# A change to a kernel

A Trainium2 kernel in Tile for eight cores. Each change is traced through the code before it is run; then its result is given, and at the end why.

## The reference

~~~python
import numpy as np
import jax
import jax.numpy as jnp
def _softmax(x, axis=-1):
    return jax.nn.softmax(x, axis=axis)
def _gelu(x):
    return jax.nn.gelu(x, approximate=True)
def _silu(x):
    return jax.nn.silu(x)
def _sigmoid(x):
    return jax.nn.sigmoid(x)
def _layernorm(x, axis=-1, eps=1e-05):
    m = jnp.mean(x, axis=axis, keepdims=True)
    v = jnp.var(x, axis=axis, keepdims=True)
    return (x - m) / jnp.sqrt(v + eps)
def _scatter_add(tgt, idx, src, axis=0):
    return tgt.at[idx].add(src)
def _segment_sum(src, seg, n):
    return jax.ops.segment_sum(src, seg, n)
kernel_name = 'mk_seq_preln_d1_jaxref_r8_5135a7'
def setup_float32(seed: int=0):
    np.random.seed(seed)
    _w = jnp.asarray
    def _L0_attn_setup():
        import math
        import jax, jax.numpy as jnp
        import numpy as np
        B, L, D_MODEL = (2, 256, 128)
        N_HEAD, HEAD_DIM = (16, 64)
        ATT_SCALE = 1.0
        key = jax.random.key(0)
        ks = jax.random.split(key, 6)
        HD = N_HEAD * HEAD_DIM
        def xavier(k, fan_in, fan_out):
            lim = math.sqrt(6.0 / (fan_in + fan_out))
            return jax.random.uniform(k, (fan_in, fan_out), jnp.float32, -lim, lim)
        return {'x': jax.random.normal(ks[0], (B, L, D_MODEL), jnp.float32), 'Wq': xavier(ks[1], D_MODEL, HD), 'bq': jnp.zeros((HD,), jnp.float32), 'Wk': xavier(ks[2], D_MODEL, HD), 'bk': jnp.zeros((HD,), jnp.float32), 'Wv': xavier(ks[3], D_MODEL, HD), 'bv': jnp.zeros((HD,), jnp.float32), 'Wo': xavier(ks[4], HD, D_MODEL), 'bo': jax.random.uniform(ks[5], (D_MODEL,), jnp.float32, -1.0 / math.sqrt(HD), 1.0 / math.sqrt(HD))}
    _L0_attn_in = _L0_attn_setup()
    def _L0_ffn_setup():
        import jax, jax.numpy as jnp
        import numpy as np
        BLOCK = 16
        _GRID = jnp.array([0.0, 0.5, 1.0, 1.5, 2.0, 3.0, 4.0, 6.0], dtype=jnp.float32)
        _MID = jnp.array([0.25, 0.75, 1.25, 1.75, 2.5, 3.5, 5.0], dtype=jnp.float32)
        def fp4_quant_dequant(x):
            shape = x.shape
            xb = x.reshape(shape[:-1] + (shape[-1] // BLOCK, BLOCK))
            scale = jnp.max(jnp.abs(xb), axis=-1, keepdims=True) / 6.0
            scale = jnp.maximum(scale, jnp.float32(1e-12))
            xn = xb / scale
            idx = jnp.searchsorted(_MID, jnp.abs(xn))
            q = _GRID[idx] * jnp.sign(xn) * scale
            return q.reshape(shape)
        def fp4_linear(x, w):
            xq = fp4_quant_dequant(x)
            wq = fp4_quant_dequant(w)
            return jnp.einsum('bsk,nk->bsn', xq, wq)
        key = jax.random.key(0)
        k1, k2, k3, k4 = jax.random.split(key, 4)
        H, I = (128, 352)
        x = jax.random.normal(k1, (4, 512, H), dtype=jnp.float32)
        w_gate = jax.random.normal(k2, (I, H), dtype=jnp.float32) * 0.02
        w_up = jax.random.normal(k3, (I, H), dtype=jnp.float32) * 0.02
        w_down = jax.random.normal(k4, (H, I), dtype=jnp.float32) * 0.02
        return {'x': x, 'w_gate': w_gate, 'w_up': w_up, 'w_down': w_down}
    _L0_ffn_in = _L0_ffn_setup()
    _d = {'L0_attn_x': _L0_attn_in['x'], 'L0_attn_Wq': _L0_attn_in['Wq'], 'L0_attn_bq': _L0_attn_in['bq'], 'L0_attn_Wk': _L0_attn_in['Wk'], 'L0_attn_bk': _L0_attn_in['bk'], 'L0_attn_Wv': _L0_attn_in['Wv'], 'L0_attn_bv': _L0_attn_in['bv'], 'L0_attn_Wo': _L0_attn_in['Wo'], 'L0_attn_bo': _L0_attn_in['bo'], 'L0_ffn_w_gate': _L0_ffn_in['w_gate'], 'L0_ffn_w_up': _L0_ffn_in['w_up'], 'L0_ffn_w_down': _L0_ffn_in['w_down']}
    _x0 = _d['L0_attn_x']
    _d['L0_attn_x'] = jax.random.normal(jax.random.fold_in(jax.random.key(0), 1), (32, 256, 128), dtype=_x0.dtype)
    del _x0
    return _d
def reference_float32(L0_attn_x, L0_attn_Wq, L0_attn_bq, L0_attn_Wk, L0_attn_bk, L0_attn_Wv, L0_attn_bv, L0_attn_Wo, L0_attn_bo, L0_ffn_w_gate, L0_ffn_w_up, L0_ffn_w_down):
    def _L0_attn_ref(x, Wq, bq, Wk, bk, Wv, bv, Wo, bo):
        import math
        import jax, jax.numpy as jnp
        import numpy as np
        B, L, D_MODEL = (2, 256, 128)
        N_HEAD, HEAD_DIM = (16, 64)
        ATT_SCALE = 1.0
        b, l, _ = x.shape
        q = (x @ Wq + bq).reshape(b, l, N_HEAD, HEAD_DIM)
        k = (x @ Wk + bk).reshape(b, l, N_HEAD, HEAD_DIM)
        v = (x @ Wv + bv).reshape(b, l, N_HEAD, HEAD_DIM)
        scale = 1.0 / math.sqrt(HEAD_DIM ** ATT_SCALE)
        scores = jnp.einsum('blhd,bmhd->bhlm', q, k) * scale
        attn = jnp.einsum('bhlm,bmhd->blhd', scores, v)
        out = attn.reshape(b, l, N_HEAD * HEAD_DIM) @ Wo + bo
        return out
    def _L0_ffn_ref(x, w_gate, w_up, w_down):
        import jax, jax.numpy as jnp
        import numpy as np
        BLOCK = 16
        _GRID = jnp.array([0.0, 0.5, 1.0, 1.5, 2.0, 3.0, 4.0, 6.0], dtype=jnp.float32)
        _MID = jnp.array([0.25, 0.75, 1.25, 1.75, 2.5, 3.5, 5.0], dtype=jnp.float32)
        def fp4_quant_dequant(x):
            shape = x.shape
            xb = x.reshape(shape[:-1] + (shape[-1] // BLOCK, BLOCK))
            scale = jnp.max(jnp.abs(xb), axis=-1, keepdims=True) / 6.0
            scale = jnp.maximum(scale, jnp.float32(1e-12))
            xn = xb / scale
            idx = jnp.searchsorted(_MID, jnp.abs(xn))
            q = _GRID[idx] * jnp.sign(xn) * scale
            return q.reshape(shape)
        def fp4_linear(x, w):
            xq = fp4_quant_dequant(x)
            wq = fp4_quant_dequant(w)
            return jnp.einsum('bsk,nk->bsn', xq, wq)
        gate = fp4_linear(x, w_gate)
        y = fp4_linear(x, w_up)
        h = jax.nn.silu(gate) * y
        return fp4_linear(h, w_down)
    x = L0_attn_x
    x = x + _L0_attn_ref(_layernorm(x, axis=-1), L0_attn_Wq, L0_attn_bq, L0_attn_Wk, L0_attn_bk, L0_attn_Wv, L0_attn_bv, L0_attn_Wo, L0_attn_bo)
    x = x + _L0_ffn_ref(_layernorm(x, axis=-1), L0_ffn_w_gate, L0_ffn_w_up, L0_ffn_w_down)
    return x
_drawn_inputs = setup_float32
def setup_float32(seed=0):
    import zlib
    import numpy as np
    out = dict(_drawn_inputs(seed))
    spreads = {'L0_attn_bq': (0.0, 0.1), 'L0_attn_bk': (0.0, 0.1), 'L0_attn_bv': (0.0, 0.1)}
    factors = {'L0_attn_bo': 8.0, 'L0_ffn_w_gate': 8.0, 'L0_ffn_w_up': 8.0, 'L0_ffn_w_down': 8.0}
    for name, (base, spread) in spreads.items():
        noise = np.random.default_rng([zlib.crc32(name.encode()), seed]).standard_normal(out[name].shape)
        drawn = base * np.exp(spread * noise) if base else spread * noise
        out[name] = jnp.asarray(drawn.astype(out[name].dtype))
    for name, factor in factors.items():
        out[name] = (out[name] * factor).astype(out[name].dtype)
    return out
def setup_inputs():
    return {k: jnp.asarray(v).astype(jnp.bfloat16) for k, v in setup_float32(0).items()}
def reference(**inputs):
    out = reference_float32(**{k: v.astype(jnp.float32) for k, v in inputs.items()})
    return jax.tree.map(lambda v: v.astype(jnp.bfloat16), out)
~~~

## The kernel

This version passes the check below. Parts that the changes do not touch are left out, as marked.

~~~python
import contextlib
from concourse import bass, mybir
from concourse.kernels.custom_comms.operand import get_peer_info
from concourse.libnrt import PhysicalAddress
from concourse.replica_groups import logical_to_physical_core_id
F32 = mybir.dt.float32
BF = mybir.dt.bfloat16
FP16 = mybir.dt.float16
U16 = mybir.dt.uint16
ALU = mybir.AluOpType
ACTF = mybir.ActivationFunctionType
AX = mybir.AxisListType
OFF = 1.0 / 16.0
EPS = 1e-5
NB = 4
WS = 16.0
D = 128
HD = 1024
I = 352
NBLK_I = I // 16
NSEND = 8
NSCYC = 0.46
LEAD = 9000.0
GROUPS = [(0, 0, 2), (1, 0, 2), (2, 0, 2), (3, 0, 1), (3, 1, 1)]
NLAST = 2
LAT = {"PE": 0, "DVE": 127, "ACT": 120, "POOL": 110, "SP": 0, "DMA": 0}
XLAT = 195
class Plan:
    def __init__(self):
        self.ops, self.writers, self.lead, self.vlead = [], {}, 0.0, None
    def op(self, eng, dur, fn, r=(), w=(), alloc=None, free=(), at=0):
        k = len(self.ops)
        lead = self.lead if self.vlead is None or eng == "PE" else self.vlead
        deps = sorted({d for key in r for d in self.writers[key]})
        for key in w:
            self.writers.setdefault(key, []).append(k)
        self.ops.append(dict(eng=eng, dur=dur, fn=fn, deps=deps, alloc=alloc, free=free, at=at, lead=lead))
# ... lines 38 to 87 left out
KCH = [(0, 128), (128, 128), (256, 96)]
def input_shard_spec():
    return {"L0_attn_x": (("core_a", "core_b", "hbm"), None, None)}
def kernel(tc, ins, outs):
    nc = tc.nc
    with contextlib.ExitStack() as stack:
        cp = stack.enter_context(tc.tile_pool(name="const", bufs=1))
        banks = [
            stack.enter_context(tc.tile_pool(name="ps%d" % i, bufs=1, space=bass.MemoryType.PSUM)) for i in range(8)
        ]
        every = [cp.tile([128, 7, 2 * D], BF, name="every%d" % b) for b in range(NB)]
# ... lines 99 to 101 left out
        stack.enter_context(tc.manual_schedule())
        body(tc, ins, outs, cp, banks, every, cc)
def body(tc, ins, outs, cp, banks, every, cc):
    nc = tc.nc
    out = outs[0]
    x_in = ins["L0_attn_x"]
    P = Plan()
    op = P.op
    T = {}
    def sb(key, shape, dt=F32):
        T[key] = cp.tile(shape, dt, name=key)
        return T[key]
    sil = cp.tile([128, 1], F32, name="sil")
    nc.vector.memset(sil[:], 0.0)
    nc.scalar.activation(sil[:], sil[:], ACTF.Silu)
    wz = cp.tile([128, 512], BF, name="wz")
    nc.vector.memset(wz[:], 0.0)
    ident = cp.tile([128, 128], F32, name="ident")
    nc.gpsimd.memset(ident[:], 0.0)
    nc.gpsimd.affine_select(
        out=ident[:], in_=ident[:], compare_op=ALU.not_equal, fill=1.0, base=0,
        pattern=[[-1, 128]], channel_multiplier=1,
    )
    cmat = cp.tile([128, 128], BF, name="cmat")
    nc.vector.tensor_scalar(out=cmat[:], in0=ident[:], scalar1=-1.0 / 128, scalar2=None, op0=ALU.add)
    identb = cp.tile([128, 128], BF, name="identb")
    nc.vector.tensor_copy(identb[:], ident[:])
    identh = cp.tile([128, 128], FP16, name="identh")
    nc.vector.tensor_copy(identh[:], ident[:])
    i8 = cp.tile([8, 8], BF, name="i8")
    nc.vector.tensor_scalar(
        out=i8[:], in0=ident[0:8, 0:8], scalar1=1.0 / (128 * OFF), scalar2=None, op0=ALU.mult
    )
    orow = cp.tile([1, 128], BF, name="orow")
    nc.vector.memset(orow[:], 1.0 / (128 * OFF))
    onesb = cp.tile([1, 128], BF, name="onesb")
    nc.vector.memset(onesb[:], 1.0)
    mhalf = cp.tile([128, 16], F32, name="mhalf")
    nc.gpsimd.memset(mhalf[:], -0.5)
    x_sb = cp.tile([128, NB, 2, D], BF, name="x_sb")
    wk = cp.tile([D, HD], BF, name="wk")
    wv = cp.tile([D, HD], BF, name="wv")
    wq = cp.tile([D, HD], BF, name="wq")
    wo = cp.tile([128, 8, D], BF, name="wo")
    brow = cp.tile([1, 2, HD], BF, name="brow")
    bq8 = cp.tile([8, D], BF, name="bq8")
    bo1 = cp.tile([1, D], BF, name="bo1")
    wgu = cp.tile([128, 6, D], BF, name="wgu")
    wd = cp.tile([D, I], BF, name="wd")
    xr = x_in.rearrange("b (p t) d -> p b t d", p=128)
    nc.sync.dma_start(out=x_sb[:], in_=xr)
    nc.scalar.dma_start(out=wk[:], in_=ins["L0_attn_Wk"][:, :])
    nc.sync.dma_start(out=brow[:, 0, :], in_=ins["L0_attn_bk"][None, :])
    nc.scalar.dma_start(out=wv[:], in_=ins["L0_attn_Wv"][:, :])
    nc.sync.dma_start(out=brow[:, 1, :], in_=ins["L0_attn_bv"][None, :])
    nc.scalar.dma_start(out=wo[:], in_=ins["L0_attn_Wo"].rearrange("(c p) o -> p c o", p=128))
    nc.sync.dma_start(out=wq[:], in_=ins["L0_attn_Wq"][:, :])
    bqv = ins["L0_attn_bq"].rearrange("(i a b e) -> i b a e", i=4, a=2, b=2)
    for i in range(4):
        nc.scalar.dma_start(out=bq8[2 * i : 2 * i + 2, :].rearrange("b (a e) -> b a e", a=2), in_=bqv[i])
    nc.sync.dma_start(out=bo1[:], in_=ins["L0_attn_bo"][None, :])
    for j, n in enumerate(("w_gate", "w_up")):
        w = ins["L0_ffn_" + n]
        nc.sync.dma_start(
            out=wgu[:, 3 * j : 3 * j + 2, :], in_=w[0:256, :].rearrange("(c p) d -> p c d", p=128)
        )
        nc.sync.dma_start(out=wgu[0:96, 3 * j + 2, :], in_=w[256:352, :])
    nc.sync.dma_start(out=wd[:], in_=ins["L0_ffn_w_down"][:, :])
    for c in (2, 5):
        nc.gpsimd.memset(wgu[96:128, c, :], 0.0)
    def bank(key, shape, dt=F32):
        def make(o):
            T[key] = banks[o["bank"]].tile(shape, dt, name="bank")
        return make
    def pe(cycles, fn, r, w, alloc=None, shape=None, dt=F32, free=()):
        if alloc:
            mk = bank(alloc, shape, dt)
            def run(o):
                mk(o)
                fn()
            op("PE", cycles * NSCYC, run, r, w, alloc=alloc, free=free)
        else:
            op("PE", cycles * NSCYC, lambda o: fn(), r, w, free=free)
    def act(dur, fn, r, w, free=()):
        op("ACT", dur, lambda o: fn(), r, w, free=free)
    def dve(dur, fn, r, w, free=()):
        op("DVE", dur, lambda o: fn(), r, w, free=free)
    def pool(dur, fn, r, w, free=()):
        op("POOL", dur, lambda o: fn(), r, w, free=free)
    for key, at in (
        ("x", 2750), ("wk", 3600), ("bk", 3650), ("wv", 4500), ("bv", 4550), ("wo", 5900), ("wq", 6700),
        ("bq", 6800), ("bo", 6900), ("wgu", 7600), ("wd", 7900), ("cm", 2200),
    ):
        op("DMA", 0, lambda o: None, w=(key,), at=at)
    def warm():
        w = T["warm"]
        for _ in range(8):
            nc.tensor.matmul(w[:], wz[:, 0:128], wz[:], start=True, stop=True)
    pe(7600, warm, (), ("warm",), alloc="warm", shape=[128, 512], free=("warm",))
    wkh = cp.tile([D, HD], FP16, name="wkh")
    wkl = cp.tile([D, HD], FP16, name="wkl")
    wvc = cp.tile([D, HD], F32, name="wvc")
    bqc = cp.tile([128, 8], F32, name="bqc")
    wqT = cp.tile([128, 8, D], F32, name="wqT")
    bob = cp.tile([128, D], F32, name="bob")
    def prep_wk(hf):
        sl = slice(hf * 512, hf * 512 + 512)
        k = "pwk%d" % hf
        def mm():
            nc.tensor.matmul(T[k][:], cmat[:], wk[:, sl], start=True, stop=False)
            nc.tensor.matmul(T[k][:], orow[:], brow[:, 0, sl], start=False, stop=True)
        pe(1024, mm, ("wk", "bk", "cm"), (k,), alloc=k, shape=[128, 512])
        act(478, lambda: nc.scalar.mul(wkh[:, sl], T[k][:], WS), (k,), ("wkh%d" % hf,))
        dve(
            602,
            lambda: nc.vector.scalar_tensor_tensor(
                out=wkl[:, sl], in0=T[k][:], scalar=WS, in1=wkh[:, sl], op0=ALU.mult, op1=ALU.subtract
            ),
            (k, "wkh%d" % hf), ("wkl%d" % hf,), free=(k,),
        )
    def prep_wv(hf):
        sl = slice(hf * 512, hf * 512 + 512)
        k = "pwv%d" % hf
        def mm():
            nc.tensor.matmul(T[k][:], cmat[:], wv[:, sl], start=True, stop=False)
            nc.tensor.matmul(T[k][:], orow[:], brow[:, 1, sl], start=False, stop=True)
        pe(1024, mm, ("wv", "bv", "cm"), (k,), alloc=k, shape=[128, 512])
        if hf == 0:
            act(478, lambda: nc.scalar.copy(wvc[:, sl], T[k][:]), (k,), ("wvc0",), free=(k,))
        else:
            dve(598, lambda: nc.vector.tensor_copy(wvc[:, sl], T[k][:]), (k,), ("wvc1",), free=(k,))
    def prep_wq():
        def mb():
            nc.tensor.matmul(T["pbq"][:], bq8[:], i8[:], start=True, stop=True)
        pe(64, mb, ("bq", "cm"), ("pbq",), alloc="pbq", shape=[128, 8])
        dve(73, lambda: nc.vector.tensor_copy(bqc[:], T["pbq"][:]), ("pbq",), ("bqc",), free=("pbq",))
        def half(hf):
            hs = slice(hf * 4, hf * 4 + 4)
            k = "pwq%d" % hf
            def mm():
                for c in range(4):
                    for a in range(2):
                        h = 4 * (hf * 2 + c // 2) + 2 * a + c % 2
                        nc.tensor.matmul(
                            T[k][a * 64 : a * 64 + 64, c, :], wq[:, h * 64 : h * 64 + 64], cmat[:],
                            start=True, stop=True,
                        )
            pe(512, mm, ("wq", "cm"), (k,), alloc=k, shape=[128, 4, D])
            dve(
                602,
                lambda: nc.vector.tensor_tensor(
                    out=wqT[:, hs, :], in0=T[k][:], in1=bqc[:, hs, None].broadcast_to([128, 4, D]), op=ALU.add
                ),
                (k, "bqc"), ("wqT%d" % hf,), free=(k,),
            )
        half(0)
        half(1)
    def prep_bo():
        pe(
            128, lambda: nc.tensor.matmul(T["pbo"][:], onesb[:], bo1[:], start=True, stop=True), ("bo", "cm"),
            ("pbo",), alloc="pbo", shape=[128, D],
        )
        act(158, lambda: nc.scalar.copy(bob[:], T["pbo"][:]), ("pbo",), ("bob",), free=("pbo",))
    wguT = cp.tile([128, 2, I], FP16, name="wguT")
    wdT = cp.tile([128, 3, D], BF, name="wdT")
    def quant_w(src, wt, nseg, nb, od, nm, perm):
        n = nb * 16
        mx = sb(nm + "mx", [128, nseg, nb])
        sc = sb(nm + "sc", [128, nseg, nb])
        rs = sb(nm + "rs", [128, nseg, nb])
        v = sb(nm + "v", [128, nseg, n])
        v2 = sb(nm + "v2", [128, nseg, n])
# ... lines 274 to 276 left out
        dve(
            69 + 1.05 * nseg * n,
            lambda: nc.vector.tensor_reduce(
                out=mx[:], in_=w4, axis=AX.X, op=ALU.max, apply_absolute_value=True
            ), (src,), (nm + "mx",),
        )
        dve(
            94,
            lambda: nc.vector.tensor_scalar(
                out=sc[:], in0=mx[:], scalar1=1.0 / 6, scalar2=1e-12, op0=ALU.mult, op1=ALU.max
            ), (nm + "mx",), (nm + "sc",),
        )
        dve(69 + 6.25 * nseg * nb, lambda: nc.vector.reciprocal(rs[:], sc[:]), (nm + "sc",), (nm + "r0",))
        dve(
            94,
            lambda: nc.vector.tensor_scalar(
                out=rs[:], in0=rs[:], scalar1=1.0 - 2.0**-14, scalar2=None, op0=ALU.mult
            ), (nm + "r0",), (nm + "rs",),
        )
        step = 3 if nseg > 1 else 1
        def seg(s0):
            s = slice(s0, s0 + step)
            z = nm + "s%d" % s0
            m = step * n
            v4 = lambda a: a[:, s].rearrange("p s (b j) -> p (s b) j", j=16)
# ... lines 302 to 335 left out
        for s0 in range(0, nseg, step):
            seg(s0)
    def prep_ffn_T():
        def gu(j):
            k = "pgT%d" % j
            def mm():
                for c, (s0, sz) in enumerate(KCH):
                    nc.tensor.transpose(T[k][:, s0 : s0 + sz], T["guq"][0:sz, 3 * j + c, :], identh[0:sz, 0:sz])
            pe(384, mm, ("guq%d" % (3 * j), "cm"), (k,), alloc=k, shape=[128, I], dt=FP16)
            act(
                344,
                lambda: nc.scalar.copy(
                    wguT[:, j, :].rearrange("p (j b) -> p b j", j=16), T[k][:].rearrange("p (b j) -> p b j", j=16)
                ), (k,), ("wguT",), free=(k,),
            )
        gu(0)
        gu(1)
        def mm():
            for c, (s0, sz) in enumerate(KCH):
                nc.tensor.transpose(T["pdT"][0:sz, c, :], T["dnq"][:, 0, s0 : s0 + sz], identb[:])
        pe(384, mm, ("dnq0", "cm"), ("pdT",), alloc="pdT", shape=[128, 3, D], dt=BF)
        def ev():
            nc.scalar.copy(wdT[:, 0:2, :], T["pdT"][:, 0:2, :])
            nc.scalar.copy(wdT[0:96, 2, :], T["pdT"][0:96, 2, :])
        act(422, ev, ("pdT",), ("wdT",), free=("pdT",))
    mv1 = cp.tile([128, NB * 2, 2], F32, name="mv1")
    st1 = cp.tile([128, NB * 2, 6], F32, name="st1")
    rstd1 = cp.tile([128, NB * 2], F32, name="rstd1")
    nb1 = cp.tile([128, NB * 2], F32, name="nb1")
    xs = x_sb[:].rearrange("p b t d -> p (b t) d")
    def ln1(b0, b1):
        sl = slice(b0 * 2, b1 * 2)
        n = (b1 - b0) * 2
        def stats():
            for i in range(b0 * 2, b1 * 2):
                nc.vector.bn_stats(out=st1[:, i, :], in_=xs[:, i, :])
            for i in range(b0 * 2, b1 * 2):
                nc.vector.bn_aggr(out=mv1[:, i, :], in_=st1[:, i, :])
        dve(277 * n, stats, ("x",), ("mv1%d" % b0,))
        def rs():
            nc.gpsimd.tensor_scalar(out=rstd1[:, sl], in0=mv1[:, sl, 1], scalar1=EPS, scalar2=None, op0=ALU.add)
            nc.gpsimd.tensor_tensor(out=rstd1[:, sl], in0=rstd1[:, sl], in1=mhalf[:, sl], op=ALU.pow)
        pool(630 + 160 * n, rs, ("mv1%d" % b0,), ("rstd1%d" % b0,))
        def nb():
            nc.vector.scalar_tensor_tensor(
                out=nb1[:, sl], in0=mv1[:, sl, 0], scalar=-1.0, in1=rstd1[:, sl], op0=ALU.mult, op1=ALU.mult
            )
            nc.vector.tensor_scalar(out=nb1[:, sl], in0=nb1[:, sl], scalar1=OFF, scalar2=None, op0=ALU.add)
        dve(280, nb, ("rstd1%d" % b0,), ["nb%d" % b for b in range(b0, b1)])
    def pre(b):
        B = str(b)
        xt = sb("xt" + B, [128, 2, D])
        xh = sb("xh" + B, [128, 2, D], FP16)
        xl = sb("xl" + B, [128, 2, D], FP16)
        xT = sb("xT" + B, [128, 4, D], FP16)
        gh = sb("gh" + B, [128, D], FP16)
        gl = sb("gl" + B, [128, D], FP16)
        for t in range(2):
            i = b * 2 + t
            act(
                387,
                lambda t=t, i=i: nc.scalar.activation(
                    xt[:, t, :], x_sb[:, b, t, :], ACTF.Identity, bias=nb1[:, i : i + 1], scale=rstd1[:, i : i + 1]
                ), ("nb" + B,), ("xt" + B,),
            )
        dve(202, lambda: nc.vector.tensor_copy(xh[:], xt[:]), ("xt" + B,), ("xh" + B,))
        el, vl, d = (dve, nc.vector, 335) if b == 0 else (pool, nc.gpsimd, 623)
        el(
            d, lambda: vl.tensor_tensor(out=xl[:], in0=xt[:], in1=xh[:], op=ALU.subtract), ("xt" + B, "xh" + B),
            ("xl" + B,),
        )
        def gram():
            n = 0
            for a, c in ((xh, xh), (xh, xl), (xl, xh)):
                for t in range(2):
                    nc.tensor.matmul(T["pG" + B][:], a[:, t, :], c[:, t, :], start=(n == 0), stop=(n == 5))
                    n += 1
        pe(768, gram, ("xh" + B, "xl" + B), ("pG" + B,), alloc="pG" + B, shape=[128, D])
        act(158, lambda: nc.scalar.copy(gh[:], T["pG" + B][:]), ("pG" + B,), ("gh" + B,))
        dve(
            202, lambda: nc.vector.tensor_tensor(out=gl[:], in0=T["pG" + B][:], in1=gh[:], op=ALU.subtract),
            ("pG" + B, "gh" + B), ("gl" + B,), free=("pG" + B,),
        )
        def tr():
            for t in range(2):
                nc.tensor.transpose(T["pX" + B][:, t, :], xh[:, t, :], identh[:])
                nc.tensor.transpose(T["pX" + B][:, 2 + t, :], xl[:, t, :], identh[:])
        pe(512, tr, ("xh" + B, "xl" + B, "cm"), ("pX" + B,), alloc="pX" + B, shape=[128, 4, D], dt=FP16)
        act(478, lambda: nc.scalar.copy(xT[:], T["pX" + B][:]), ("pX" + B,), ("xT" + B,), free=("pX" + B,))
        xb = sb("xb" + B, [128, 2, D])
        pool(
            623,
            lambda: nc.gpsimd.tensor_tensor(
                out=xb[:], in0=x_sb[:, b], in1=bob[:, None, :].broadcast_to([128, 2, D]), op=ALU.add
            ), ("bob", "x"), ("xb" + B,),
        )
    def attn(b):
        B = str(b)
        gh, gl = T["gh" + B], T["gl" + B]
        u = [sb("u%d_" % hf + B, [128, 512]) for hf in range(2)]
        z = [sb("z%d_" % hf + B, [128, 4, D]) for hf in range(2)]
        kvh = sb("kvh" + B, [128, 8, 64], FP16)
        kvl = sb("kvl" + B, [128, 8, 64], FP16)
        mh = sb("mh" + B, [128, D], FP16)
        ml = sb("ml" + B, [128, D], FP16)
        def stU(hf):
            k = "pU%d_" % hf + B
            sl = slice(hf * 512, hf * 512 + 512)
            def mm():
                nc.tensor.matmul(T[k][:], gh[:], wkh[:, sl], start=True, stop=False)
                nc.tensor.matmul(T[k][:], gh[:], wkl[:, sl], start=False, stop=False)
                nc.tensor.matmul(T[k][:], gl[:], wkh[:, sl], start=False, stop=True)
            pe(1536, mm, ("gh" + B, "gl" + B, "wkh%d" % hf, "wkl%d" % hf), (k,), alloc=k, shape=[128, 512])
            act(478, lambda: nc.scalar.mul(u[hf][:], T[k][:], 1.0 / WS), (k,), ("u%d_" % hf + B,), free=(k,))
        kK = "pK" + B
        def stK(hf):
            def mm():
                for i in range(8):
                    h = hf * 8 + i
                    r = (h % 2) * 64
                    nc.tensor.matmul(
                        T[kK][r : r + 64, h // 2, :], wvc[:, h * 64 : h * 64 + 64], u[hf][:, i * 64 : i * 64 + 64],
                        start=True, stop=True,
                    )
            r = ("u%d_" % hf + B, "wvc%d" % hf)
            if hf == 0:
                pe(1100, mm, r, (kK + "0",), alloc=kK, shape=[128, 8, 64])
            else:
                pe(1100, mm, r + (kK + "0",), (kK,))
        def stZ():
            k0, k1 = "pZ0" + B, "pZ1" + B
            op("PE", 0, lambda o: bank(k0, [128, 4, D])(o), ("kvh" + B,), (k0 + "a",), alloc=k0)
            def mm():
                zp = (T[k0], T[k1])
                for i in range(4):
                    for kv, st, sp in ((kvh, True, False), (kvl, False, True)):
                        for a in range(2):
                            for r in range(2):
                                h = 4 * i + 2 * a + r
                                rr = slice(r * 64, r * 64 + 64)
                                nc.tensor.matmul(
                                    zp[r][a * 64 : a * 64 + 64, i, :], kv[rr, h // 2, :], wo[rr, h // 2, :],
                                    start=st, stop=sp,
                                )
# ... lines 480 to 482 left out
        def stM(hf):
            k = "pM" + B
            def mm():
                for i in range(4):
                    nc.tensor.matmul(
                        T[k][:], wqT[:, 2 * i + hf, :], z[hf][:, i, :], start=(hf + i == 0), stop=(hf * 4 + i == 7)
                    )
            r = ("z%d_" % hf + B, "wqT0", "wqT1")
            if hf == 0:
                pe(2048, mm, r, (k + "0",), alloc=k, shape=[128, D])
            else:
                pe(2048, mm, r + (k + "0",), (k,))
        stU(0)
        stU(1)
        stK(0)
        stK(1)
        act(
            478, lambda: nc.scalar.mul(kvh[:], T[kK][:], 0.125), (kK,), ("kvh" + B,)
        )
        dve(
            602,
            lambda: nc.vector.scalar_tensor_tensor(
                out=kvl[:], in0=T[kK][:], scalar=0.125, in1=kvh[:], op0=ALU.mult, op1=ALU.subtract
            ), (kK, "kvh" + B), ("kvl" + B,), free=(kK,),
        )
        stZ()
        stM(0)
        stM(1)
        act(158, lambda: nc.scalar.copy(mh[:], T["pM" + B][:]), ("pM" + B,), ("mh" + B,))
        dve(
            202, lambda: nc.vector.tensor_tensor(out=ml[:], in0=T["pM" + B][:], in1=mh[:], op=ALU.subtract),
            ("pM" + B, "mh" + B), ("ml" + B,), free=("pM" + B,),
        )
    orr = out.rearrange("(r b) (p t) d -> b p r (t d)", r=8, p=128)
    def ffn(g, b, t0, nt, last):
        B, G = str(b), "_%d" % g
        ts = slice(t0, t0 + nt)
        xT, mh, ml, xb = T["xT" + B], T["mh" + B], T["ml" + B], T["xb" + B]
        el, vl = (dve, nc.vector) if last else (pool, nc.gpsimd)
        epool = lambda n: (69 + 1.05 * n) if last else (60 + 2.2 * n)
        W = nt * D
        x2 = sb("x2" + G, [128, nt, D])
        def mmA():
            for t in range(nt):
                o = T["pA" + G][:, t, :]
                nc.tensor.matmul(o, xT[:, t0 + t, :], mh[:], start=True, stop=False)
                nc.tensor.matmul(o, xT[:, 2 + t0 + t, :], mh[:], start=False, stop=False)
                nc.tensor.matmul(o, xT[:, t0 + t, :], ml[:], start=False, stop=True)
        pe(384 * nt, mmA, ("xT" + B, "mh" + B, "ml" + B), ("pA" + G,), alloc="pA" + G, shape=[128, nt, D])
        dve(
            69 + 1.05 * W,
            lambda: nc.vector.tensor_tensor(out=x2[:], in0=T["pA" + G][:], in1=xb[:, ts], op=ALU.add),
            ("pA" + G, "xb" + B), ("x2" + G,), free=("pA" + G,),
        )
        st2 = sb("st2" + G, [128, nt, 6])
        mv2 = sb("mv2" + G, [128, nt, 2])
        def stats():
            for t in range(nt):
                nc.vector.bn_stats(out=st2[:, t, :], in_=x2[:, t, :])
            for t in range(nt):
                nc.vector.bn_aggr(out=mv2[:, t, :], in_=st2[:, t, :])
        dve(277 * nt + 60, stats, ("x2" + G,), ("mv2" + G,))
        rstd2 = sb("rstd2" + G, [128, nt])
        def rst():
            nc.gpsimd.tensor_scalar(out=rstd2[:], in0=mv2[:, :, 1], scalar1=EPS, scalar2=None, op0=ALU.add)
            nc.gpsimd.tensor_tensor(out=rstd2[:], in0=rstd2[:], in1=mhalf[:, 0:nt], op=ALU.pow)
        pool(630 + 160 * nt, rst, ("mv2" + G,), ("rstd2" + G,))
        xc = sb("xc" + G, [128, nt, D])
        dve(
            69 + 1.05 * W,
            lambda: nc.vector.tensor_tensor(
                out=xc[:], in0=x2[:], in1=mv2[:, :, 0:1].broadcast_to([128, nt, D]), op=ALU.subtract
            ), ("mv2" + G,), ("xc" + G,),
        )
        nb = nt * 8
        f4 = lambda a: a[:].rearrange("p t (b j) -> p (t b) j", j=16)
        fb = lambda a: a[:].rearrange("p t b -> p (t b)")
        bb = lambda a: fb(a)[:, :, None].broadcast_to([128, nb, 16])
        mx = sb("mx" + G, [128, nt, 8])
        dve(
            69 + 1.05 * W,
            lambda: nc.vector.tensor_reduce(out=fb(mx), in_=f4(xc), axis=AX.X, op=ALU.max, apply_absolute_value=True),
            ("xc" + G,), ("mx" + G,),
        )
        rbc = rstd2[:, :, None].broadcast_to([128, nt, 8])
        s0 = sb("s0" + G, [128, nt, 8])
        sc = sb("sc" + G, [128, nt, 8])
        r0 = sb("r0" + G, [128, nt, 8])
        rs = sb("rs" + G, [128, nt, 8])
        dve(
            85,
            lambda: nc.vector.scalar_tensor_tensor(
                out=s0[:], in0=mx[:], scalar=1.0 / 6, in1=rbc, op0=ALU.mult, op1=ALU.mult
            ), ("mx" + G, "rstd2" + G), ("s0" + G,),
        )
        dve(
            77, lambda: nc.vector.tensor_scalar(out=sc[:], in0=s0[:], scalar1=1e-12, scalar2=None, op0=ALU.max),
            ("s0" + G,), ("sc" + G,),
        )
        dve(69 + 6.25 * nb, lambda: nc.vector.reciprocal(r0[:], sc[:]), ("sc" + G,), ("r0" + G,))
        dve(
            85, lambda: nc.vector.tensor_tensor(out=rs[:], in0=r0[:], in1=rbc, op=ALU.mult), ("r0" + G,), ("rs" + G,)
        )
        xn = sb("xn" + G, [128, nt, D])
        el(
            epool(W), lambda: vl.tensor_tensor(out=f4(xn), in0=f4(xc), in1=bb(rs), op=ALU.mult), ("rs" + G,),
            ("xn" + G,),
        )
        c_ = sb("c_" + G, [128, nt, D])
        act(93 + 0.83 * W, lambda: nc.scalar.activation(c_[:], xn[:], ACTF.Abs, scale=2.0**22), ("xn" + G,), ("c_" + G,))
        t1 = sb("t1" + G, [128, nt, D])
        t2 = t1
        dve(
            69 + 1.05 * W,
            lambda: nc.vector.scalar_tensor_tensor(
                out=t1[:], in0=c_[:], scalar=1.5 * 2.0**22, in1=xn[:], op0=ALU.max, op1=ALU.add
            ), ("c_" + G,), ("t1" + G,),
        )
        dve(
            69 + 1.05 * W,
            lambda: nc.vector.scalar_tensor_tensor(
                out=t2[:], in0=c_[:], scalar=1.5 * 2.0**22, in1=t1[:], op0=ALU.max, op1=ALU.subtract, reverse1=True
            ), ("t1" + G,), ("t2" + G,),
        )
        xq = sb("xq" + G, [128, nt, D], FP16)
        el(
            epool(W), lambda: vl.tensor_tensor(out=f4(xq), in0=f4(t2), in1=bb(sc), op=ALU.mult), ("t2" + G,),
            ("xq" + G,),
        )
        def mmT():
            for t in range(nt):
                nc.tensor.transpose(T["pQ" + G][:, t, :], xq[:, t, :], identh[:])
        pe(160 * nt, mmT, ("xq" + G,), ("pQ" + G,), alloc="pQ" + G, shape=[128, nt, D], dt=FP16)
        xqT = sb("xqT" + G, [128, nt, D], FP16)
        act(50 + 0.83 * W, lambda: nc.scalar.copy(xqT[:], T["pQ" + G][:]), ("pQ" + G,), ("xqT" + G,), free=("pQ" + G,))
        h = sb("h" + G, [128, nt, I])
        def gate_up(t):
            kg, ku, ks = "pg%d" % t + G, "pu%d" % t + G, "sg%d" % t + G
            pe(
                380, lambda: nc.tensor.matmul(T[kg][:], xqT[:, t, :], wguT[:, 0, :], start=True, stop=True),
                ("xqT" + G, "wguT"), (kg,), alloc=kg, shape=[128, I],
            )
            pe(
                380, lambda: nc.tensor.matmul(T[ku][:], xqT[:, t, :], wguT[:, 1, :], start=True, stop=True),
                ("xqT" + G, "wguT"), (ku,), alloc=ku, shape=[128, I],
            )
            sg = sb(ks, [128, I])
            act(344, lambda: nc.scalar.activation(sg[:], T[kg][:], ACTF.Silu), (kg,), (ks,), free=(kg,))
            dve(
                435, lambda: nc.vector.tensor_tensor(out=h[:, t, :], in0=sg[:], in1=T[ku][:], op=ALU.mult),
                (ks, ku), ("h" + G,), free=(ku,),
            )
# ... lines 635 to 667 left out
        dve(
            69 + 0.26 * nt * I,
            lambda: nc.vector.tensor_scalar(
                out=ht[:].bitcast(U16), in0=hv[:].bitcast(U16), scalar1=256.0, scalar2=None, op0=ALU.add
            ), ("hv" + G,), ("ht" + G,),
        )
        dve(
            69 + 0.26 * nt * I,
            lambda: nc.vector.tensor_scalar(
                out=hb[:].bitcast(U16), in0=ht[:].bitcast(U16), scalar1=0xFE00, scalar2=None, op0=ALU.bitwise_and
            ), ("ht" + G,), ("hb" + G,),
        )
        for t in range(nt):
            dve(
                252, lambda t=t: nc.vector.tensor_tensor(out=v4(hq)[:, t], in0=v4(hb)[:, t], in1=bc(hsb)[:, t], op=ALU.mult),
                ("hb" + G, "hsb" + G), ("hq" + G,),
            )
        def mmH():
            for t in range(nt):
                for c, (c0, sz) in enumerate(KCH):
                    nc.tensor.transpose(T["pH" + G][0:sz, t, c, :], hq[:, t, c0 : c0 + sz], identb[:])
        pe(400 * nt, mmH, ("hq" + G,), ("pH" + G,), alloc="pH" + G, shape=[128, nt, 3, D], dt=BF)
        hT = sb("hT" + G, [128, nt, 3, D], BF)
        act(
            50 + 213 * nt, lambda: nc.scalar.copy(hT[:, :, 0:2, :], T["pH" + G][:, :, 0:2, :]), ("pH" + G,),
            ("hT" + G,),
        )
        act(
            50 + 107 * nt, lambda: nc.scalar.copy(hT[0:96, :, 2, :], T["pH" + G][0:96, :, 2, :]), ("pH" + G,),
            ("hT" + G,), free=("pH" + G,),
        )
        def mmD():
            for t in range(nt):
                for c, (c0, sz) in enumerate(KCH):
                    nc.tensor.matmul(
                        T["pD" + G][:, t, :], hT[0:sz, t, c, :], wdT[0:sz, c, :], start=(c == 0), stop=(c == 2)
                    )
        pe(400 * nt, mmD, ("hT" + G, "wdT"), ("pD" + G,), alloc="pD" + G, shape=[128, nt, D])
        if "mine" + B not in T:
            sb("mine" + B, [128, 2, D], BF)
        mine = T["mine" + B]
        dve(
            69 + 1.05 * W,
            lambda: nc.vector.tensor_tensor(out=mine[:, ts], in0=T["pD" + G][:], in1=x2[:], op=ALU.add),
            ("pD" + G,), ("mine" + B,), free=("pD" + G,),
        )
    def send(b):
        flat = T["mine%d" % b][:].rearrange("p t d -> p (t d)")
        def go():
            nc.scalar.dma_start(out=orr[b, :, 0, :], in_=flat)
            for arm in tc.SwitchCoreId([mybir.EngineType.Pool, mybir.EngineType.SP]):
                rank = arm.logical % 8
                if rank == 0:
                    cc.wait_entry_barrier(synchronizes=[every[b][:]])
                    cc.wait_inc(cc.sems[b], 7 * NSEND, acquire=[every[b][:]])
                    nc.sync.dma_start(out=orr[b, :, 1:8, :], in_=every[b][:])
                else:
                    phys = logical_to_physical_core_id(arm.logical - rank, arm.node_id_4)
                    peer = get_peer_info(arm.pa, PhysicalAddress.from_phys(phys, node_id=arm.pa.node_id))
                    mask, n = 0, 0
                    for e in range(16):
                        bit = 1 << ((e + 4) % 16)
                        if n < NSEND and peer.peer_dma_mask & bit:
                            mask, n = mask | bit, n + 1
                    cc.remote_dma(
                        every[b][:, rank - 1, :], flat, remote_sem=cc.sems[b],
                        pid=peer.peer_pid, routing_id=peer.peer_routing_id, dma_engine_mask=mask,
                    )
        op("POOL", 300, lambda o: go(), ("mine%d" % b,), ())
    P.lead = (NB + 2) * LEAD
    ln1(0, 1)
    P.lead = (NB - 2) * LEAD
    ln1(1, NB)
    P.lead = (NB - 1) * LEAD
    prep_bo()
    for b in range(NB):
        P.lead = (NB - 1 - b) * LEAD
        pre(b)
    P.lead = (NB - 1) * LEAD
    prep_wk(0)
    prep_wk(1)
    prep_wv(0)
    prep_wv(1)
    prep_wq()
    quant_w("wgu", wgu[:], 6, 8, FP16, "gu", False)
    quant_w("wd", wd[:, None, :], 1, NBLK_I, BF, "dn", True)
    prep_ffn_T()
    for b in range(NB):
# ... lines 756 to 758 left out
        P.vlead = None
    for g, (b, t0, nt) in enumerate(GROUPS):
        P.lead = (NB - 1 - b) * LEAD
        ffn(g, b, t0, nt, g >= len(GROUPS) - NLAST)
    for b in range(NB):
        P.lead = (NB - 1 - b) * LEAD
# ... lines 765 to 769 left out
~~~

## The check

Each version is built for the chip and then run in the instruction-level simulator with its race detector on. The run must end, and the outputs must be finite and agree with the reference within bounds. A version can fail by a data race, a semaphore race, a deadlock, NaN or inf, wrong values, a read of memory that it has not written, or a refusal by the build. The simulator fills memory that was never written with NaN and refuses most reads of bytes that still belong to an earlier tile. Tile gives a tile its slot at its first write; tiles of one tag take their slots in the order in which the code first writes them, while other ready work may be reordered; a deadlock over slots is found when the kernel is built.

## Change 1, to the kernel above

~~~diff
--- before.py
+++ after.py
@@ -128,9 +128,9 @@
     nc.vector.tensor_copy(identb[:], ident[:])
     identh = cp.tile([128, 128], FP16, name="identh")
     nc.vector.tensor_copy(identh[:], ident[:])
-    i8 = cp.tile([8, 8], BF, name="i8")
+    i16 = cp.tile([16, 16], BF, name="i16")
     nc.vector.tensor_scalar(
-        out=i8[:], in0=ident[0:8, 0:8], scalar1=1.0 / (128 * OFF), scalar2=None, op0=ALU.mult
+        out=i16[:], in0=ident[0:16, 0:16], scalar1=1.0 / (128 * OFF), scalar2=None, op0=ALU.mult
     )
     orow = cp.tile([1, 128], BF, name="orow")
     nc.vector.memset(orow[:], 1.0 / (128 * OFF))
@@ -144,7 +144,7 @@
     wq = cp.tile([D, HD], BF, name="wq")
     wo = cp.tile([128, 8, D], BF, name="wo")
     brow = cp.tile([1, 2, HD], BF, name="brow")
-    bq8 = cp.tile([8, D], BF, name="bq8")
+    bq16 = cp.tile([16, 64], BF, name="bq16")
     bo1 = cp.tile([1, D], BF, name="bo1")
     wgu = cp.tile([128, 6, D], BF, name="wgu")
     wd = cp.tile([D, I], BF, name="wd")
@@ -156,9 +156,7 @@
     nc.sync.dma_start(out=brow[:, 1, :], in_=ins["L0_attn_bv"][None, :])
     nc.scalar.dma_start(out=wo[:], in_=ins["L0_attn_Wo"].rearrange("(c p) o -> p c o", p=128))
     nc.sync.dma_start(out=wq[:], in_=ins["L0_attn_Wq"][:, :])
-    bqv = ins["L0_attn_bq"].rearrange("(i a b e) -> i b a e", i=4, a=2, b=2)
-    for i in range(4):
-        nc.scalar.dma_start(out=bq8[2 * i : 2 * i + 2, :].rearrange("b (a e) -> b a e", a=2), in_=bqv[i])
+    nc.sync.dma_start(out=bq16[:], in_=ins["L0_attn_bq"].rearrange("(h e) -> h e", h=16))
     nc.sync.dma_start(out=bo1[:], in_=ins["L0_attn_bo"][None, :])
     for j, n in enumerate(("w_gate", "w_up")):
         w = ins["L0_ffn_" + n]
@@ -203,7 +201,6 @@
     wvc = cp.tile([D, HD], F32, name="wvc")
     bqc = cp.tile([128, 8], F32, name="bqc")
     wqT = cp.tile([128, 8, D], F32, name="wqT")
-    bob = cp.tile([128, D], F32, name="bob")
     def prep_wk(hf):
         sl = slice(hf * 512, hf * 512 + 512)
         k = "pwk%d" % hf
@@ -232,7 +229,12 @@
             dve(598, lambda: nc.vector.tensor_copy(wvc[:, sl], T[k][:]), (k,), ("wvc1",), free=(k,))
     def prep_wq():
         def mb():
-            nc.tensor.matmul(T["pbq"][:], bq8[:], i8[:], start=True, stop=True)
+            sel = i16[:].rearrange("k (i a b) -> k a i b", i=4, a=2)
+            for a in range(2):
+                nc.tensor.matmul(
+                    T["pbq"][a * 64 : a * 64 + 64, :].rearrange("p (i b) -> p i b", i=4), bq16[:], sel[:, a],
+                    start=True, stop=True,
+                )
         pe(64, mb, ("bq", "cm"), ("pbq",), alloc="pbq", shape=[128, 8])
         dve(73, lambda: nc.vector.tensor_copy(bqc[:], T["pbq"][:]), ("pbq",), ("bqc",), free=("pbq",))
         def half(hf):
@@ -256,12 +258,6 @@
             )
         half(0)
         half(1)
-    def prep_bo():
-        pe(
-            128, lambda: nc.tensor.matmul(T["pbo"][:], onesb[:], bo1[:], start=True, stop=True), ("bo", "cm"),
-            ("pbo",), alloc="pbo", shape=[128, D],
-        )
-        act(158, lambda: nc.scalar.copy(bob[:], T["pbo"][:]), ("pbo",), ("bob",), free=("pbo",))
     wguT = cp.tile([128, 2, I], FP16, name="wguT")
     wdT = cp.tile([128, 3, D], BF, name="wdT")
     def quant_w(src, wt, nseg, nb, od, nm, perm):
@@ -422,13 +418,6 @@
                 nc.tensor.transpose(T["pX" + B][:, 2 + t, :], xl[:, t, :], identh[:])
         pe(512, tr, ("xh" + B, "xl" + B, "cm"), ("pX" + B,), alloc="pX" + B, shape=[128, 4, D], dt=FP16)
         act(478, lambda: nc.scalar.copy(xT[:], T["pX" + B][:]), ("pX" + B,), ("xT" + B,), free=("pX" + B,))
-        xb = sb("xb" + B, [128, 2, D])
-        pool(
-            623,
-            lambda: nc.gpsimd.tensor_tensor(
-                out=xb[:], in0=x_sb[:, b], in1=bob[:, None, :].broadcast_to([128, 2, D]), op=ALU.add
-            ), ("bob", "x"), ("xb" + B,),
-        )
     def attn(b):
         B = str(b)
         gh, gl = T["gh" + B], T["gl" + B]
@@ -517,7 +506,7 @@
     def ffn(g, b, t0, nt, last):
         B, G = str(b), "_%d" % g
         ts = slice(t0, t0 + nt)
-        xT, mh, ml, xb = T["xT" + B], T["mh" + B], T["ml" + B], T["xb" + B]
+        xT, mh, ml = T["xT" + B], T["mh" + B], T["ml" + B]
         el, vl = (dve, nc.vector) if last else (pool, nc.gpsimd)
         epool = lambda n: (69 + 1.05 * n) if last else (60 + 2.2 * n)
         W = nt * D
@@ -525,15 +514,13 @@
         def mmA():
             for t in range(nt):
                 o = T["pA" + G][:, t, :]
-                nc.tensor.matmul(o, xT[:, t0 + t, :], mh[:], start=True, stop=False)
+                nc.tensor.matmul(o, identb[:], x_sb[:, b, t0 + t, :], start=True, stop=False)
+                nc.tensor.matmul(o, onesb[:], bo1[:], start=False, stop=False)
+                nc.tensor.matmul(o, xT[:, t0 + t, :], mh[:], start=False, stop=False)
                 nc.tensor.matmul(o, xT[:, 2 + t0 + t, :], mh[:], start=False, stop=False)
                 nc.tensor.matmul(o, xT[:, t0 + t, :], ml[:], start=False, stop=True)
-        pe(384 * nt, mmA, ("xT" + B, "mh" + B, "ml" + B), ("pA" + G,), alloc="pA" + G, shape=[128, nt, D])
-        dve(
-            69 + 1.05 * W,
-            lambda: nc.vector.tensor_tensor(out=x2[:], in0=T["pA" + G][:], in1=xb[:, ts], op=ALU.add),
-            ("pA" + G, "xb" + B), ("x2" + G,), free=("pA" + G,),
-        )
+        pe(640 * nt, mmA, ("bo", "xT" + B, "mh" + B, "ml" + B), ("pA" + G,), alloc="pA" + G, shape=[128, nt, D])
+        act(50 + 0.83 * W, lambda: nc.scalar.copy(x2[:], T["pA" + G][:]), ("pA" + G,), ("x2" + G,), free=("pA" + G,))
         st2 = sb("st2" + G, [128, nt, 6])
         mv2 = sb("mv2" + G, [128, nt, 2])
         def stats():
@@ -548,9 +535,9 @@
             nc.gpsimd.tensor_tensor(out=rstd2[:], in0=rstd2[:], in1=mhalf[:, 0:nt], op=ALU.pow)
         pool(630 + 160 * nt, rst, ("mv2" + G,), ("rstd2" + G,))
         xc = sb("xc" + G, [128, nt, D])
-        dve(
-            69 + 1.05 * W,
-            lambda: nc.vector.tensor_tensor(
+        el(
+            epool(W),
+            lambda: vl.tensor_tensor(
                 out=xc[:], in0=x2[:], in1=mv2[:, :, 0:1].broadcast_to([128, nt, D]), op=ALU.subtract
             ), ("mv2" + G,), ("xc" + G,),
         )
@@ -572,36 +559,34 @@
         dve(
             85,
             lambda: nc.vector.scalar_tensor_tensor(
-                out=s0[:], in0=mx[:], scalar=1.0 / 6, in1=rbc, op0=ALU.mult, op1=ALU.mult
+                out=s0[:], in0=mx[:], scalar=2.0**14 / 6, in1=rbc, op0=ALU.mult, op1=ALU.mult
             ), ("mx" + G, "rstd2" + G), ("s0" + G,),
         )
         dve(
-            77, lambda: nc.vector.tensor_scalar(out=sc[:], in0=s0[:], scalar1=1e-12, scalar2=None, op0=ALU.max),
+            77, lambda: nc.vector.tensor_scalar(out=sc[:], in0=s0[:], scalar1=1e-12 * 2.0**14, scalar2=None, op0=ALU.max),
             ("s0" + G,), ("sc" + G,),
         )
         dve(69 + 6.25 * nb, lambda: nc.vector.reciprocal(r0[:], sc[:]), ("sc" + G,), ("r0" + G,))
         dve(
             85, lambda: nc.vector.tensor_tensor(out=rs[:], in0=r0[:], in1=rbc, op=ALU.mult), ("r0" + G,), ("rs" + G,)
         )
-        xn = sb("xn" + G, [128, nt, D])
+        xn = sb("xn" + G, [128, nt, D], FP16)
         el(
             epool(W), lambda: vl.tensor_tensor(out=f4(xn), in0=f4(xc), in1=bb(rs), op=ALU.mult), ("rs" + G,),
             ("xn" + G,),
         )
-        c_ = sb("c_" + G, [128, nt, D])
-        act(93 + 0.83 * W, lambda: nc.scalar.activation(c_[:], xn[:], ACTF.Abs, scale=2.0**22), ("xn" + G,), ("c_" + G,))
-        t1 = sb("t1" + G, [128, nt, D])
-        t2 = t1
-        dve(
-            69 + 1.05 * W,
-            lambda: nc.vector.scalar_tensor_tensor(
-                out=t1[:], in0=c_[:], scalar=1.5 * 2.0**22, in1=xn[:], op0=ALU.max, op1=ALU.add
-            ), ("c_" + G,), ("t1" + G,),
-        )
-        dve(
-            69 + 1.05 * W,
-            lambda: nc.vector.scalar_tensor_tensor(
-                out=t2[:], in0=c_[:], scalar=1.5 * 2.0**22, in1=t1[:], op0=ALU.max, op1=ALU.subtract, reverse1=True
+        t1 = sb("t1" + G, [128, nt, D], FP16)
+        t2 = sb("t2" + G, [128, nt, D], FP16)
+        dve(
+            69 + 0.26 * W,
+            lambda: nc.vector.tensor_scalar(
+                out=t1[:].bitcast(U16), in0=xn[:].bitcast(U16), scalar1=256.0, scalar2=None, op0=ALU.add
+            ), ("xn" + G,), ("t1" + G,),
+        )
+        dve(
+            69 + 0.26 * W,
+            lambda: nc.vector.tensor_scalar(
+                out=t2[:].bitcast(U16), in0=t1[:].bitcast(U16), scalar1=0xFE00, scalar2=None, op0=ALU.bitwise_and
             ), ("t1" + G,), ("t2" + G,),
         )
         xq = sb("xq" + G, [128, nt, D], FP16)
@@ -698,18 +683,17 @@
         )
         def mmD():
             for t in range(nt):
+                nc.tensor.matmul(T["pD" + G][:, t, :], ident[:], x2[:, t, :], start=True, stop=False)
                 for c, (c0, sz) in enumerate(KCH):
                     nc.tensor.matmul(
-                        T["pD" + G][:, t, :], hT[0:sz, t, c, :], wdT[0:sz, c, :], start=(c == 0), stop=(c == 2)
+                        T["pD" + G][:, t, :], hT[0:sz, t, c, :], wdT[0:sz, c, :], start=False, stop=(c == 2)
                     )
-        pe(400 * nt, mmD, ("hT" + G, "wdT"), ("pD" + G,), alloc="pD" + G, shape=[128, nt, D])
+        pe(900 * nt, mmD, ("hT" + G, "x2" + G, "wdT"), ("pD" + G,), alloc="pD" + G, shape=[128, nt, D])
         if "mine" + B not in T:
             sb("mine" + B, [128, 2, D], BF)
         mine = T["mine" + B]
-        dve(
-            69 + 1.05 * W,
-            lambda: nc.vector.tensor_tensor(out=mine[:, ts], in0=T["pD" + G][:], in1=x2[:], op=ALU.add),
-            ("pD" + G,), ("mine" + B,), free=("pD" + G,),
+        act(
+            50 + 0.83 * W, lambda: nc.scalar.copy(mine[:, ts], T["pD" + G][:]), ("pD" + G,), ("mine" + B,), free=("pD" + G,),
         )
     def send(b):
         flat = T["mine%d" % b][:].rearrange("p t d -> p (t d)")
@@ -739,7 +723,6 @@
     P.lead = (NB - 2) * LEAD
     ln1(1, NB)
     P.lead = (NB - 1) * LEAD
-    prep_bo()
     for b in range(NB):
         P.lead = (NB - 1 - b) * LEAD
         pre(b)
~~~

### Trace

1. The hunks in order, without judgement:
- `i8` [8,8] becomes `i16` [16,16]; `bq8` [8,128] becomes `bq16` [16,64].
- Four scalar-queue DMAs of `bq` become one sync-queue DMA.
- `bob` goes.
- `mb` becomes two matmuls into the partition halves of `pbq`.
- `prep_bo`, bank key `pbo`, and `xb` go.
- `mmA` gains two matmuls in front (x and bo); `x2` is now a ScalarE copy of `pA`.
- `xc` moves to `el`/`vl`.
- `s0` and its floor are scaled by 2^14. `xn`, `t1`, `t2` become FP16; `c_` goes; rounding is done on U16 bits.
- `mmD` gains an fp32 identity matmul of `x2`; `mine` is now a ScalarE copy of `pD`.
- The `prep_bo()` call goes.

2. Bias of q. Does the new layout put each value where the old one did? Old: `bqv` is `i b a e`, so row 2i+b, column a*64+e of `bq8` held bq[((i*2+a)*2+b)*64+e], and the matmul put it at partition a*64+e, column 2i+b. New: `bq16[h, e]` is bq[h*64+e], and `sel[:, a]` picks columns h = 4i+2a+b of `i16`.
- i=0,a=0,b=0: h=0 goes to partitions 0-63, column 0.
- i=1,a=1,b=0: h=6 goes to partitions 64-127, column 2; old row 2, a=1 was ((1*2+1)*2+0)=6.
- i=3,a=1,b=1: h=15, column 7.
`half` uses `h = 4 * (hf * 2 + c // 2) + 2 * a + c % 2`; for hf=1, c=3, a=1 this is 15, at column hf*4+c = 7. The placements match, and the factor 1/(128*OFF) = 0.125 is kept.

3. Legality of those matmuls. The stationary operand is [16,64] BF and the moving one [16,4,2] BF, both from partition 0. The output is 64 partitions from 0 or 64, viewed as 4 by 2. Does the second `start=True` damage the first half? The Trainium skill's PSUM page gives the cleared region as bank times the quadrants written: quadrants 0-1 for a=0 and 2-3 for a=1. They are disjoint, and neither half accumulates. All 128 by 8 elements are written before `tensor_copy(bqc[:], T["pbq"][:])`. `bq16` is written whole by its DMA, and `i16` by the VectorE op from `ident[0:16, 0:16]`, which is filled before it.

4. Removed names. `bob` and `xb` were read by `pre` and `ffn`; both readers go in the diff, and `T["xb" + B]` leaves the tuple. `op` looks up `self.writers[key]`, so a surviving read of "bob" or "xb" would raise KeyError; the printed lines have none. The key "bo", now read by `pe(640 * nt, mmA, ("bo", ...`, is still written by the `("bo", 6900)` DMA entry. `onesb` and `bo1` stay defined and are filled by memset and DMA.

5. `mmA` for group 0 (b=0, t0=0, nt=2).
- t=0: `identb` times `x_sb[:, 0, 0, :]` with start gives x. `onesb` [1,128] with `bo1` [1,128] adds bo to all 128 rows. Three FP16 matmuls follow, the last with stop.
- t=1: `start=True` clears the bits of the same bank, but the t=0 group has already taken its last matmul, and data is not cleared.
- Group 4 (b=3, t0=1, nt=1) reads `x_sb[:, 3, 1, :]` and `xT[:, 1]`, `xT[:, 3]`, in range.
Each matmul pairs equal dtypes, BF with BF and FP16 with FP16, and the sum is fp32 in PSUM. The products by 1.0 are exact, so `x2` equals the former pA + (x + bo) up to summation order. The plan names no "x" or "cm" dependency here, but `xT` follows `xh` and the transposes, which need both.

6. `x2` on ScalarE. It reads PSUM and writes F32 SBUF; both are allowed. `pA` has one reader, which also frees it. `stats` waits on "x2", `xc` on "mv2", and `mmD` now names "x2" too. For non-last groups `xc` runs on GpSimd: its operands `x2`, `mv2` and `xc` are all SBUF tiles, so the PSUM ban is not touched. `mv2` comes from VectorE and is a cross-engine dependency seen through tile accesses. `mx` on VectorE waits on "xc". In last groups all of it stays on VectorE.

7. Numbers of the rounding. Let v be the normalized value over the block scale, with |v| up to 6. `sc` holds scale*2^14, `r0` its reciprocal, so `xn` = v*2^-14 in FP16. The smallest normal FP16 is 2^-14, that is v=1.
- v=6: exponent field 3, mantissa 0x200, bits 0x0E00. Adding 0x100 gives 0x0F00; masking with 0xFE00 gives 0x0E00, which is 6.
- v=1.3: bits about 0x0533; plus 0x100 is 0x0633; masked 0x0600, which is 1.5.
- v=0.6: subnormal, 614 = 0x0266; plus 0x100 is 0x0366; masked 0x0200, which is 0.5.
- v=0.8: 819 = 0x0333; plus 0x100 is 0x0433; masked 0x0400, which is 1.
- v=-6: 0x8E00 stays 0x8E00, since the mask keeps the sign.
The grid 0, 0.5, 1, 1.5, 2, 3, 4, 6 comes out whole. The largest sum is near 0x8F00, so U16 does not overflow, and fp32 holds it exactly. `xq` = t2*sc = q*2^-14*scale*2^14, so the factors cancel. The floor 1e-12*2^14 matches as well.

8. Does rounding early to FP16 move values over a midpoint? `searchsorted` sends a tie down, while this sends it up, and FP16 first rounds v within about 2^-11 relative (2^-11 absolute below 1). Only elements within that width below one of seven midpoints flip, a few in a thousand, each by one grid step. A flip is half a step of error against half a step the other way, an effect spread over a 128-term sum. The printed `ht`/`hb` lines apply the same add 256 and mask 0xFE00 to `hv`, and a single kept mantissa bit there needs the same FP16 scaling. How FP16 subnormals fare in GpSimd is a separate question: the Trainium skill does not say. Finite values follow if they are kept. If GpSimd flushed them, every 0.5 in the non-last groups would vanish; no printed line indicates a flush.

9. `mmD`, group 0: `ident` F32 with `x2[:, t, :]` F32, start, K=128; then three BF matmuls of K=128, 128, 96 without start, stop on c=2. An F32 pair is already used by `stK` (`wvc`, `u`). Each t closes before the next start. The result is x2 + down projection in fp32, and `mine[:, ts]` takes the one rounding to BF, as before. Groups 3 and 4 write t=0 and t=1 of `mine3`, and `send(3)` waits on key "mine3", which both ops write.

10. Space and bank plan. `bob`, four `xb` and five `c_` go; `t2` becomes its own FP16 tile while `xn` and `t1` halve. SBUF shrinks. `pA` and `pD` stay at most 1 KiB per partition, within one bank. The scheduler that gives out banks is left out; the bank keys keep one alloc and one free each, with "pbo" removed as a pair.

11. Weighing. No race, unwritten read or illegal operand follows from the printed lines. The riskiest new access is the GpSimd write and read of subnormal FP16 in `xn` and `t2`; the bit arithmetic in step 7 closes its values, with residual doubt on the midpoint flips against the bounds. The forecast is a pass, with wrong values as the main alternative.

Verdict before the run: it passes the check (chance of passing: 84 in 100).

### Result

The version gave wrong values.

~~~text
AssertionError: relative error 2.494703e-02 > 2e-2
assert 0.024947033134924367 < 0.02
~~~

## Trying a fix

Step 8 found the mechanism but judged it harmless: `xn` in FP16 lands on a midpoint, and `scalar1=256.0` sends it up. These flips likely lift the error to 2.494703e-02, over 2e-2. Repair needs `xn` unrounded until the grid decision, with F32 rounding under the same 2^14 scale.

~~~diff
--- before.py
+++ after.py
@@ -571,21 +571,23 @@
             85, lambda: nc.vector.tensor_tensor(out=rs[:], in0=r0[:], in1=rbc, op=ALU.mult), ("r0" + G,), ("rs" + G,)
         )
-        xn = sb("xn" + G, [128, nt, D], FP16)
+        xn = sb("xn" + G, [128, nt, D])
         el(
             epool(W), lambda: vl.tensor_tensor(out=f4(xn), in0=f4(xc), in1=bb(rs), op=ALU.mult), ("rs" + G,),
             ("xn" + G,),
         )
-        t1 = sb("t1" + G, [128, nt, D], FP16)
-        t2 = sb("t2" + G, [128, nt, D], FP16)
-        dve(
-            69 + 0.26 * W,
-            lambda: nc.vector.tensor_scalar(
-                out=t1[:].bitcast(U16), in0=xn[:].bitcast(U16), scalar1=256.0, scalar2=None, op0=ALU.add
-            ), ("xn" + G,), ("t1" + G,),
-        )
-        dve(
-            69 + 0.26 * W,
-            lambda: nc.vector.tensor_scalar(
-                out=t2[:].bitcast(U16), in0=t1[:].bitcast(U16), scalar1=0xFE00, scalar2=None, op0=ALU.bitwise_and
+        c_ = sb("c_" + G, [128, nt, D])
+        act(93 + 0.83 * W, lambda: nc.scalar.activation(c_[:], xn[:], ACTF.Abs, scale=2.0**22), ("xn" + G,), ("c_" + G,))
+        t1 = sb("t1" + G, [128, nt, D])
+        t2 = t1
+        dve(
+            69 + 1.05 * W,
+            lambda: nc.vector.scalar_tensor_tensor(
+                out=t1[:], in0=c_[:], scalar=1.5 * 2.0**8, in1=xn[:], op0=ALU.max, op1=ALU.add
+            ), ("c_" + G,), ("t1" + G,),
+        )
+        dve(
+            69 + 1.05 * W,
+            lambda: nc.vector.scalar_tensor_tensor(
+                out=t2[:], in0=c_[:], scalar=1.5 * 2.0**8, in1=t1[:], op0=ALU.max, op1=ALU.subtract, reverse1=True
             ), ("t1" + G,), ("t2" + G,),
         )
~~~

With `xn` = v*2^-14 in F32, the floor 1.5*2^8 gives a spacing of 0.5*2^-14 below v=2, twice that below 4 and four times below 8, so the grid is decided at fp32 precision and `sc` cancels the scale. The ScalarE op returns and may shift the left-out schedule; five `c_` tiles fit where the passing kernel held them. The rest of the change stays. The main risk is a second source of error in the matmul residuals. Chance of passing: 88 in 100.

The patched version passed the check.

The run bears out the narrowed input and U16 rounding of `xn` as the fault's place, though widening and new rounding were not run apart; no chip run was made. The patch cures it and adds no ordering beyond its data flow. It gives up the change's FP16 `xn`, `t1`, `t2` and its removal of `c_`. The `ht`/`hb` lines round likewise, and the passing kernel has them too; the lines that fill `hv` are left out, so that it is FP16 under such a scale is inferred from the `256.0` and `0xFE00` applied to its bits.

## Why change 1 failed

The deciding rule comes from the code's arithmetic: a value at most half an FP16 step below a midpoint rounds onto it. That half-step is 2^-11 in v below 2, 2^-10 in [2,4) and 2^-9 in [4,8). Each flip is a full grid step. F32 `xn` protected these lines before. A chip that rounds `xn` to nearest in FP16 would flip values in the same way (not run).

The trace in hindsight. Step 8 found the place and dismissed it: "a few in a thousand, each by one grid step. A flip is half a step of error against half a step the other way". That measures against the unquantized value. The check compares with the output of a reference that quantizes too, so a flip costs a whole step in the quantized value. "Spread over a 128-term sum" does not help either: independent errors keep their relative rms through a sum.

Estimated for normal data (not run), the flip count is nearer one in a thousand, yet steps of 1 and 2 weigh heavily, and `xq` is off by roughly 1% rms. Step 8 never followed that error through gate, up and `h` into the `ht`/`hb` quantizer, where small shifts cross further midpoints. Its comparison with that path fails: flips there meet no further quantizer, only `mmD`, which is likely why the passing kernel could bear them.

Step 7 tested values away from midpoints; its bit patterns recount correctly. The subnormal doubt in steps 8 and 11 is not needed to explain the failure: flushing would erase every 0.5 in the non-last groups and likely give a larger error (not run). The patched version has no FP16 `xn` or `t2`, so its run alone does not exclude a flush in the GpSimd read of an FP16 `t2`. Step 11 was wrong to rank that doubt above the midpoint flips, which follow from the arithmetic alone.

To carry over. When a change narrows the input of a quantizer whose result is compared with a quantized reference, sum flip probability times the squared full grid step, and carry that error through any later quantizer before calling it small.
